# A change to a kernel

A Trainium2 kernel in raw Bass. Each change is traced through the code before it is run; then its result is given, and at the end why.

## The inputs

From the reference program:

~~~python
kernel_name = 'mk_gnn_resnorm_d2_gnn_r32_fd6e8e'
~~~

The reference program's inputs, by name, type and shape:

~~~text
x: float32 [3125, 64]
src: int32 [100000]
dst: int32 [100000]
L0_gnn_W1l: float32 [64, 512]
L0_gnn_W1r: float32 [64, 512]
L0_gnn_att1: float32 [8, 64]
L0_gnn_b1: float32 [64]
L0_gnn_W2l: float32 [64, 256]
L0_gnn_W2r: float32 [64, 256]
L0_gnn_att2: float32 [4, 64]
L0_gnn_b2: float32 [64]
L1_gnn_W1: float32 [64, 256]
L1_gnn_b1: float32 [256]
L1_gnn_W2: float32 [256, 256]
L1_gnn_b2: float32 [256]
L1_gnn_W3: float32 [256, 64]
L1_gnn_b3: float32 [64]
~~~

## The kernel

This version passes the check below. Parts that the changes do not touch are left out, as marked.

~~~python
from contextlib import ExitStack
import concourse.bass as bass
from concourse import mybir
F32 = mybir.dt.float32
BF16 = mybir.dt.bfloat16
F16 = mybir.dt.float16
I32 = mybir.dt.int32
ALU = mybir.AluOpType
ACT = mybir.ActivationFunctionType
AX = mybir.AxisListType
N, D, E = 3125, 64, 100000
HID = 256
SLOPE = 0.2
EPS = 1e-5
T = 125
G = E // T
WN = 32
NW = -(-N // WN)
Q = 4
R = 3
U = -(-(G + NW - 1) // (Q * R)) * R
UT = U * Q
SLOTS = UT * T
QT = Q * T
NT = N // T
TG = 5
BG = 3
BLK = 100
NB = UT // BLK
GQ, GR = 4, 4
GU = G // GQ
KT = G // BLK
CH = 120
BIG = 1.5e38
FAR = 1e4
XW = D + 1
PAD = NW * WN
NQ = 5
CU = Q * NQ
NCH = UT // CU
SL = NQ * T
XR = 6
S3 = 3 * D
AHEAD = (1, 3)
assert UT % CU == 0 and NCH % XR == 3 and BLK % CU == 0 and UT % BLK == 0 and N % T == 0 and E % T == 0 and U % R == 0 and NT % TG == 0 and UT // BLK % BG == 0 and G % BLK == 0 and GU % GR == 0
class Program:
    def __init__(self, ctx):
        self.ctx, self.sems = ctx, {}
class Layer:
    def __init__(self, nm, H, Wl, Wr, att, bias, x_node, x_rows, next_table, next_node, v_d, max_d, norm):
        self.nm, self.H, self.Wl, self.Wr, self.att, self.bias = nm, H, Wl, Wr, att, bias
# ... lines 52 to 83 stand in the diff
    return turn.back((n - q + NQ - 1) // NQ), (q - n) % NQ
class Link:
    def __init__(self, eng, sem):
        self.eng, self.sem, self.n = eng, sem, 0
    def __call__(self, ins):
        self.n += 1
        ins.then_inc(self.sem, 1)
        self.eng.wait_ge(self.sem, self.n)
class Dma:
    def __init__(self, eng, sem):
        self.eng, self.sem, self.n = eng, sem, 0
    def start(self, out, in_, elements=False):
        self.n += 16
        self.eng.dma_start(out, in_, allow_slow_non_contiguous=elements).then_inc(self.sem, 16)
    def wait(self):
        self.eng.wait_ge(self.sem, self.n)
def peeled(eng, count, body):
    body(0, True, False)
    with eng.Fori(1, count - 1) as i:
        body(i, False, False)
    body(count - 1, False, True)
def loop3(eng, body):
    peeled(eng, U // R, body)
def sbuf(nc, ctx, name, shape, dt=F32):
    return ctx.enter_context(nc.sbuf_tensor(name, shape, dt))
def psum(nc, ctx, name, shape=(128, 512)):
    return ctx.enter_context(nc.psum_tensor(name, list(shape), F32))
def semaphore(nc, k, name):
    if name not in k.sems:
        k.sems[name] = (k.ctx if name.startswith(("L", "st_")) else k.passes).enter_context(nc.semaphore(name))
    return k.sems[name]
def clear(nc, sems):
    with nc.Block() as block:
        @block.gpsimd
        def _(pool):
            for sem in sems[0::4]:
                pool.sem_clear(sem)
        @block.vector
        def _(dve):
            for sem in sems[1::4]:
                dve.sem_clear(sem)
        @block.scalar
        def _(act):
            for sem in sems[2::4]:
                act.sem_clear(sem)
        @block.sync
        def _(sp):
            for sem in sems[3::4]:
                sp.sem_clear(sem)
def build_staircase(nc, k, a, ctx0, x0):
    k.ident = sbuf(nc, ctx0, "ident", [128, 128])
    k.node_in_window = sbuf(nc, ctx0, "node_in_window", [T, WN])
    k.dst_local = sbuf(nc, ctx0, "dst_local", [T, UT])
    k.src_idx = sbuf(nc, ctx0, "src_idx", [T, UT], I32)
    k.win_idx = sbuf(nc, ctx0, "win_idx", [BLK, NB], I32)
    k.unit_row = sbuf(nc, ctx0, "unit_row", [128, NCH, CU + 1])
    k.row_idx = sbuf(nc, ctx0, "row_idx", [T, NT], I32)
    k.max_idx = sbuf(nc, ctx0, "max_idx", [T, NT], I32)
    k.pcol = sbuf(nc, ctx0, "pcol", [128, 1])
    k.alone = sbuf(nc, ctx0, "alone", [T, NT])
    with ExitStack() as ctx:
        dg = sbuf(nc, ctx, "dg", [BLK, G // BLK, T], I32)
        gnum_i = sbuf(nc, ctx, "gnum_i", [BLK, G // BLK], I32)
        ucol_i = sbuf(nc, ctx, "ucol_i", [BLK, NB], I32)
        pcol_i = sbuf(nc, ctx, "pcol_i", [128, 1], I32)
        niw_i = sbuf(nc, ctx, "niw_i", [T, WN], I32)
        lastw_i = sbuf(nc, ctx, "lastw_i", [BLK, G // BLK], I32)
        gnum = sbuf(nc, ctx, "gnum", [BLK, G // BLK])
        key = sbuf(nc, ctx, "key", [BLK, G // BLK])
        ucol = sbuf(nc, ctx, "ucol", [BLK, NB])
        key_all = sbuf(nc, ctx, "key_all", [BLK, G])
        cmp = sbuf(nc, ctx, "cmp", [128, UT])
        gcnt = sbuf(nc, ctx, "gcnt", [BLK, NB])
        gidx = sbuf(nc, ctx, "gidx", [BLK, NB], I32)
        wcol = sbuf(nc, ctx, "wcol", [BLK, NB])
        w32 = sbuf(nc, ctx, "w32", [BLK, NB])
        wrow1 = sbuf(nc, ctx, "wrow1", [128, UT + 1])
        wrow = wrow1[:, 1:UT + 1]
# ... lines 162 to 191 left out
        lims = sbuf(nc, ctx, "lims", [2 * NCH, 2, SL])
        pres = sbuf(nc, ctx, "pres", [2 * NCH, 2, SL])
# ... lines 194 to 196 left out
        s = {n: k.setup.enter_context(nc.semaphore("st_" + n)) for n in (
            "load", "iota", "ident0", "ident", "dve", "dve2", "dve3", "store", "transposed", "pad",
            "load2", "sides", "last", "upto2", "node", "keys", "lim", "x_pad", "dloc", "dl0", "row0", "pre", "pre_dma", "below0", "below")}
# ... lines 200 to 202 left out
        with nc.Block() as block:
            @block.sync
            def _(sp):
# ... lines 206 to 213 left out
                st = Dma(sp, s["store"])
# ... lines 215 to 218 left out
                la = Dma(sp, s["last"])
# ... lines 220 to 255 left out
        with nc.Block() as block:
# ... lines 257 to 276 left out
            def _(sp):
                st = Dma(sp, s["store"])
# ... lines 279 to 292 left out
        with nc.Block() as block:
# ... lines 294 to 380 left out
            def _(sp):
                st = Dma(sp, s["store"])
# ... lines 383 to 399 left out
                for j in range(Q):
                    d0.start(k.unit_row[32 * j:32 * j + 8, :, CU],
                             bass.AP(k.dl0_d.tensor, j * NQ, [[0, 8], [CU, NCH]]), elements=True)
# ... lines 403 to 430 left out
def prepare_layer(nc, k, ctx, lay):
# ... lines 432 to 443 left out
    lay.xs = [sbuf(nc, ctx, f"{lay.nm}e_xs{r}", [T, CU, XW]) for r in range(XR)]
    lay.gath = [semaphore(nc, k, f"{lay.nm}e_gath{r}") for r in range(XR)]
# ... lines 446 to 450 left out
    with ExitStack() as tmp:
# ... lines 452 to 477 left out
        with nc.Block() as block:
            @block.sync
            def _(sp):
                list_windows(k, sp, lay, fixed(0))
# ... lines 482 to 493 left out
                load_windows(k, sp, lay, fixed(0))
                ld.wait()
            @block.gpsimd
            def _(pool):
# ... lines 498 to 502 left out
                for r in range(XR):
                    pool.memset(lay.xs[r][:, :, D:XW], 1.0).then_inc(s["ones"], 1)
                pool.wait_ge(s["ones"], XR)
# ... lines 506 to 572 left out
                                  ps_l[0:T, 0:NT * H], ALU.add).then_inc(s["used"], 1)
            @block.tensor
            def _(pe):
                def turn(t):
                    if t >= 2:
                        pe.wait_ge(s["xT_copied"], t - 1)
                    pe.transpose(ps_t[t % 2][:, 0:T], xx[:, t, :], k.ident[0:T, 0:T]).then_inc(s["xT"], 1)
                pe.wait_ge(s["dve"], 1)
                pe.wait_ge(s["xx"], 1)
                turn(0)
                for t in range(NT):
                    if t + 1 < NT:
                        turn(t + 1)
                    pe.wait_ge(s["xT_copied"], t + 1)
                    if t == 0:
                        pe.wait_ge(s["dve"], C + 7)
                    if t >= 2:
                        pe.wait_ge(s["relu"], t - 1)
                    pe.matmul(ps_z[t % 2][0:T, 0:H * D], xxT[t % 3][:], lay.w_abs[:],
                              start=True, stop=True).then_inc(s["z"], 1)
                    pe.matmul(ps_l[0:T, t * H:(t + 1) * H], xxT[t % 3][:], lay.w_lin[:, 0:H],
                              start=True, stop=True).then_inc(s["lin"], 1)
            @block.scalar
            def _(act):
                def copy_xT(t):
                    act.wait_ge(s["xT"], t + 1)
                    if t >= 3:
                        act.wait_ge(s["lin"], t - 2)
                    act.activation(xxT[t % 3][:], ps_t[t % 2][:, 0:T], ACT.Copy).then_inc(s["xT_copied"], 1)
                act.activation(x3[:, :, 0, :], lay.x_node[:], ACT.Copy).then_inc(s["part"], 1)
                act.activation(xx[:, :, D:2 * D], lay.x_node[:], ACT.Copy).then_inc(s["xx"], 1)
                act.wait_ge(s["rest"], 1)
                act.activation(x3[:, :, 1, :], rest[:], ACT.Copy).then_inc(s["part"], 1)
                copy_xT(0)
                for t in range(NT):
                    if t + 1 < NT:
                        copy_xT(t + 1)
                    act.wait_ge(s["z"], t + 1)
                    if t >= 2:
                        act.wait_ge(s["used"], 2 * t - 2)
                    act.activation(rel[:, t % 2, :], ps_z[t % 2][0:T, 0:H * D], ACT.Relu,
                                   scale=1.0 - SLOPE).then_inc(s["relu"], 1)
def edge_pass(nc, k, lay):
    H, C, HV = lay.H, lay.C, lay.HV
    HL = H // HV
    ZR = 2
    NE = 3 * C
    VX = HV * XW
    LAST = NCH + 4
    SCALE = 2 * 128
    with ExitStack() as ctx:
        ph, nm = "e_", lay.nm + "e_"
        dlb = [sbuf(nc, ctx, f"{nm}dlb{r}", [3 * WN, CU * T], BF16) for r in range(3)]
        oht = [sbuf(nc, ctx, f"{nm}oht{r}", [3 * WN, CU * T], BF16) for r in range(2)]
        ohc = [sbuf(nc, ctx, f"{nm}ohc{r}", [T, CU, WN]) for r in range(2)]
        row = [sbuf(nc, ctx, f"{nm}row{r}", [128, CU + 1]) for r in range(2)]
        lim = [sbuf(nc, ctx, f"{nm}lim{r}", [128, SL + 1]) for r in range(3)]
        pre = [sbuf(nc, ctx, f"{nm}pre{r}", [128, SL]) for r in range(3)]
        xT = [sbuf(nc, ctx, f"{nm}xT{r}", [128, QT]) for r in range(5)]
        rl = [sbuf(nc, ctx, f"{nm}rl{r}", [128, QT]) for r in range(NE)]
        f = [sbuf(nc, ctx, f"{nm}f{r}", [128, QT]) for r in range(3)]
        lg = [sbuf(nc, ctx, f"{nm}lg{r}", [128, SL]) for r in range(3)]
        fw = sbuf(nc, ctx, nm + "fw", [128, SL])
        mx = [sbuf(nc, ctx, f"{nm}mx{r}", [128, SL]) for r in range(2)]
        cin = [sbuf(nc, ctx, f"{nm}cin{r}", [128, 1]) for r in range(2)]
        fall = sbuf(nc, ctx, nm + "fall", [128, 2])
        falls = [sbuf(nc, ctx, f"{nm}falls{r}", [128, Q]) for r in range(2)]
        where = [sbuf(nc, ctx, f"{nm}where{r}", [128, HV * 128]) for r in range(2)]
        scl = [sbuf(nc, ctx, f"{nm}scl{r}", [128, HV, Q]) for r in range(2)]
        keep = [sbuf(nc, ctx, f"{nm}keep{r}", [128, HV, Q]) for r in range(2)]
        me = [sbuf(nc, ctx, f"{nm}me{r}", [T, CU, H]) for r in range(2)]
        ae = [sbuf(nc, ctx, f"{nm}ae{r}", [T, CU, H]) for r in range(2)]
        p = [sbuf(nc, ctx, f"{nm}p{r}", [T, NQ, HV, WN, HL]) for r in range(3)]
        acc = [sbuf(nc, ctx, f"{nm}acc{r}", [128, Q, VX]) for r in range(NQ)]
        ps_x = [psum(nc, ctx, f"{nm}ps_x{r}") for r in range(2)]
        ps_z = [psum(nc, ctx, f"{nm}ps_z{r}") for r in range(ZR)]
        ps_l = psum(nc, ctx, nm + "ps_l")
# ... lines 650 to 656 stand in the diff
        xw, wins, ld_x, ld_w = lay.xw, lay.wins, lay.ld_x, lay.ld_w
        ld_d = [semaphore(nc, k, f"{ph}ld_d{r}") for r in range(3)]
        ld_l = [semaphore(nc, k, f"{ph}ld_l{r}") for r in range(3)]
        m_store = [semaphore(nc, k, f"{ph}m_store{r}") for r in range(2)]
        v_store = [semaphore(nc, k, f"{ph}v_store{r}") for r in range(NQ)]
        lay.max_in = semaphore(nc, k, lay.nm + "max_in")
        GB = 16 * CU
        SCANS = Q + 6
        LEFT = 5
        def four(tile, cols):
            return tile[0:T, 0:cols * 128].rearrange("p (i j x) -> p j i x", j=Q, x=128 // Q)[:, :, :, 0:H]
        def units(tile, i0, i1):
            return tile[:].rearrange("p (j i) h -> p j i h", i=NQ)[:, :, i0:i1, :]
        with nc.Block() as block:
            @block.gpsimd
            def _(pool):
                for c in map(fixed, range(lay.ahead, NCH)):
                    if c.after(XR):
                        pool.wait_ge(s["v_ready"], c.val(CU, CU * (1 - XR)))
                    for n in range(CU):
                        u = c.val(CU, n)
                        pool.indirect_dma_start(xs[c.slot(XR)][:, n, 0:D], None, lay.x_rows,
                                                bass.IndirectOffsetOnAxis(k.src_idx[:, u:u + 1], 0)).then_inc(gath[c.slot(XR)], 16)
                for r in range(2):
                    pool.wait_ge(m_store[r], 16 * ((NCH + 1 - r) // 2))
                for i in range(NT):
                    pool.indirect_dma_start(lay.node_max[:, i, :], None, lay.max_d,
                                            bass.IndirectOffsetOnAxis(k.max_idx[:, i:i + 1], 0)).then_inc(lay.max_in, 16)
            @block.sync
            def _(sp):
                sp.wait_ge(s["init"], 8)
                def limits(c):
                    r = c.slot(3)
                    if c.after(3):
                        sp.wait_ge(s["falls_ready"], c.val(1, -2))
                    for j in range(Q):
                        at = c.val(CU * T, j * SL)
                        sp.dma_start(lim[r][32 * j:32 * j + H, 0:SL],
                                     bass.AP(k.lim_d.tensor, at, [[0, H], [1, SL]])).then_inc(ld_l[r], 16)
                        sp.dma_start(pre[r][32 * j:32 * j + H, :],
                                     bass.AP(k.pre_d.tensor, at, [[0, H], [1, SL]])).then_inc(ld_l[r], 16)
                def body(c, q):
                    if q:
                        return
                    r = c.slot(3)
                    if c.there():
                        if c.after(3):
# ... lines 704 to 710 stand in the diff
                        if c.after(3):
                            sp.wait_ge(s["oht_ready"], c.val(1, -2))
                        sp.dma_start(dlb[r][:], bass.AP(k.dloc_d.tensor, c.val(CU * T), [[0, 3 * WN], [1, CU * T]])).then_inc(ld_d[r], 16)
                    b = c.back(1)
                    if c.after(1) and b.there():
                        limits(b)
                    b = c.back(4)
                    if c.after(4) and b.there():
                        sp.wait_ge(s["left"], b.val(LEFT, 2))
                        sp.dma_start(bass.AP(lay.max_d.tensor, b.val(CU * H), [[UT * H, T], [1, CU * H]]),
                                     me[b.slot(2)][:].rearrange("p u h -> p (u h)")).then_inc(m_store[b.slot(2)], 16)
                chunks(sp, LAST, body)
                for r in range(2):
                    sp.wait_ge(m_store[r], 16 * ((NCH + 1 - r) // 2))
            @block.tensor
            def _(pe):
                def turn(c, q):
                    r = c.slot(XR)
                    if q == 0:
                        pe.wait_ge(gath[r], c.uses(XR) * GB)
                        pe.wait_ge(ld_x[c.slot(3)], c.uses(3) * 16 * CU)
# ... lines 732 to 738 stand in the diff
                        pe.transpose(ps[0:D, j * T:(j + 1) * T], xs[r][:, n, 0:D], k.ident[0:T, 0:T])
                    for j in range(Q):
                        n = j * NQ + q
                        ins = pe.matmul(ps[D:128, j * T:(j + 1) * T], xw[c.slot(3)][:, n, :],
                                        oht[c.slot(2)][:, n * T:(n + 1) * T], start=True, stop=True)
                    ins.then_inc(s["x_ready"], 1)
                def project(c, q, part):
                    g = c.slot(XR) * NQ + q
                    if part == 0:
                        pe.wait_ge(s["xT_ready"], c.val(NQ, q + 1))
                    if c.after(1) or C * q + part >= ZR:
                        pe.wait_ge(s["relu_done"], c.val(NQ * C, q * C + part - ZR + 1))
                    pe.matmul(ps_z[(C * g + part) % ZR][:, 0:QT], lay.w_abs[:, part * 128:(part + 1) * 128], xT[q][:],
                              start=True, stop=True).then_inc(s["z_ready"], 1)
                def reduce(c, q):
                    g = c.slot(XR) * NQ + q
                    if c.after(1) or q:
                        pe.wait_ge(s["logit_copied"], c.val(NQ, q))
                    pe.wait_ge(s["combined"], c.val(NQ * (C - 1), (q + 1) * (C - 1)))
                    for j in range(Q):
                        pe.matmul(ps_l[32 * j:32 * j + 32, 0:T], lay.w_lin[:],
                                  xT[q][:, j * T:(j + 1) * T], start=True, stop=False)
                    for j in range(Q):
                        ins = pe.matmul(ps_l[32 * j:32 * j + 32, 0:T], lay.sign_sum[:],
                                        f[g % 3][:, j * T:(j + 1) * T], start=False, stop=True)
                    ins.then_inc(s["logit_ready"], 1)
                def maxima_out(c):
# ... lines 766 to 772 stand in the diff
                def fifth_out(c):
# ... lines 774 to 780 stand in the diff
                        ins = pe.matmul(ps_t[:, SCALE + v * Q:SCALE + (v + 1) * Q], where[c.slot(2)][:, v * 128:(v + 1) * 128],
                                        falls[c.slot(2)][:], start=True, stop=True)
# ... lines 783 to 789 stand in the diff
                def sums(c, q, n):
                    u = Q * q + n
                    st = c.slot(XR) * Q + u // NQ
                    if u % NQ == 0:
                        pe.wait_ge(s["p_ready"], c.val(Q, u // NQ + 1))
                    if n % 2 == 0 and (c.after(1) or u >= 4):
                        pe.wait_ge(s["chain"], c.val(CU, u - 2))
                    for v in range(HV):
                        ins = pe.matmul(ps_v[u // 2 % 2][:, u % 2 * VX + v * XW:u % 2 * VX + (v + 1) * XW],
                                        p[st % 3][:, u % NQ, v, :, :].rearrange("e n h -> e (n h)"),
                                        xs[c.slot(XR)][:, u, :], start=True, stop=True)
                    if n % 2:
                        ins.then_inc(s["v_ready"], 2)
                pe.wait_ge(s["init"], 8)
                def body(c, q):
                    if c.there():
                        turn(c, q)
                    zc, zq = lag(c, q, 1)
                    bc, bq = lag(c, q, 15)
                    rc, rq = lag(c, q, 3)
                    for part in range(4):
                        if part % (4 // C) == 0 and (c.after(1) or q >= 1) and zc.there():
                            project(zc, zq, part // (4 // C))
                        if c.after(3) and bc.there():
                            sums(bc, bq, part)
                    if (c.after(1) or q >= 3) and rc.there():
                        reduce(rc, rq)
                    b = c.back(2)
                    if c.after(2) and b.there():
                        if q == 0:
                            maxima_out(b)
                        if q == 1:
                            fifth_out(b)
                        if q == 2:
                            weights_out(b)
                chunks(pe, LAST, body)
            @block.scalar
            def _(act):
                def copy_xT(c, q):
                    g = c.slot(XR) * NQ + q
                    act.wait_ge(s["x_ready"], c.val(NQ, q + 1))
                    if c.after(1):
                        act.wait_ge(s["logit_ready"], c.val(NQ, q - 4))
                    act.activation(xT[q][:], ps_x[g % 2][:, 0:QT], ACT.Copy).then_inc(s["xT_ready"], 1)
                def relu(c, q, part):
                    n = (c.slot(XR) * NQ + q) * C + part
                    act.wait_ge(s["z_ready"], c.val(NQ * C, q * C + part + 1))
                    if part == 0 and (c.after(1) or q >= 3):
                        act.wait_ge(s["combined"], c.val(NQ * (C - 1), (C - 1) * (q - 2)))
                    act.activation(rl[n % NE][:], ps_z[n % ZR][:, 0:QT], ACT.Relu, scale=1.0 - SLOPE).then_inc(s["relu_done"], 1)
                def copy_logit(c, q):
                    g = c.slot(XR) * NQ + q
                    act.wait_ge(s["logit_ready"], c.val(NQ, q + 1))
                    if q == 0 and c.after(3):
                        act.wait_ge(s["turned"], c.val(3, -6))
                    act.activation(lg[c.slot(3)][:, q * T:(q + 1) * T], ps_l[:, 0:T],
                                   ACT.Copy).then_inc(s["logit_copied"], 1)
                def exponentials(c):
                    act.wait_ge(s["less"], c.val(1, 1))
                    act.activation(lg[c.slot(3)][:], lg[c.slot(3)][:], ACT.Exp).then_inc(s["exp"], 1)
                def leave_maxima(c):
                    act.wait_ge(s["turned"], c.val(3, 1))
                    if c.after(2):
                        act.wait_ge(m_store[c.slot(2)], c.uses(2, 0) * 16)
                    act.activation(units(me[c.slot(2)], 0, 4), four(ps_t, 4), ACT.Copy).then_inc(s["left"], 1)
                def leave_fifth(c):
                    act.wait_ge(s["turned"], c.val(3, 2))
                    if c.after(2):
                        act.wait_ge(s["p_ready"], c.val(Q, -Q))
                        act.wait_ge(s["keep_ready"], c.val(1, -1))
                    fifth = ps_t[0:T, 0:256].rearrange("p (b j x) -> p b j x", b=2, j=Q)
                    act.activation(units(me[c.slot(2)], 4, 5)[:, :, 0, :], fifth[:, 0, :, 0:H], ACT.Copy).then_inc(s["left"], 1)
                    act.activation(units(ae[c.slot(2)], 4, 5)[:, :, 0, :], fifth[:, 1, :, 0:H], ACT.Copy).then_inc(s["left"], 1)
                    act.activation(scl[c.slot(2)][:].rearrange("p v j -> p (v j)"), ps_t[:, SCALE:SCALE + HV * Q],
                                   ACT.Exp).then_inc(s["left"], 1)
                def leave_weights(c):
                    act.wait_ge(s["turned"], c.val(3, 3))
                    act.activation(units(ae[c.slot(2)], 0, 4), four(ps_t, 4), ACT.Copy).then_inc(s["left"], 1)
                def store(c, q):
                    act.wait_ge(s["chain"], c.val(CU, Q * (q + 1)))
                    act.dma_start(bass.AP(lay.v_d.tensor, c.val(CU * WN * H * XW, q * Q * WN * H * XW),
                                          [[VX, 128], [WN * H * XW, Q], [1, VX]]), acc[q][:]).then_inc(v_store[q], 16)
                act.wait_ge(s["init"], 8)
                def body(c, q):
                    lc, lq = lag(c, q, 4)
                    if (c.after(1) or q >= 4) and lc.there():
                        copy_logit(lc, lq)
                    b = c.back(2)
                    if c.after(2) and b.there():
                        if q == 1:
                            leave_maxima(b)
                        if q == 2:
                            leave_fifth(b)
                        if q == 3:
                            leave_weights(b)
                    if c.there():
                        copy_xT(c, q)
                    zc, zq = lag(c, q, 1)
                    if (c.after(1) or q >= 1) and zc.there():
                        for part in range(C):
# ... lines 890 to 899 stand in the diff
            def _(dve):
                def spread_hot(c):
                    if c.after(2):
                        dve.wait_ge(s["x_ready"], c.val(NQ, -NQ))
                    dve.wait_ge(ld_d[c.slot(3)], c.uses(3) * 16)
                    dve.tensor_scalar(oht[c.slot(2)][:], dlb[c.slot(3)][:], lay.oht_node[0:3 * WN, :], None,
                                      ALU.is_equal).then_inc(s["oht_ready"], 1)
                def sum_hot(c):
                    dve.tensor_tensor(ohc[c.slot(2)][:], k.dst_local[:, bass.ds(c.val(CU), CU)].unsqueeze(2).to_broadcast([T, CU, WN]),
                                      k.node_in_window[:].unsqueeze(1).to_broadcast([T, CU, WN]),
                                      ALU.is_equal).then_inc(s["ohc_ready"], 1)
# ... lines 911 to 917 stand in the diff
                    dve.wait_ge(s["relu_done"], c.val(NQ * C, C * q + part + 1))
                    if part == 1 and (c.after(1) or q >= 3):
                        dve.wait_ge(s["logit_ready"], c.val(NQ, q - 2))
                    if part > 1:
                        dve.wait_ge(s["combined"], c.val(NQ * (C - 1), (C - 1) * q + part - 1))
                    dve.scalar_tensor_tensor(out=f[g % 3][:], in0=rl[(C * g + part) % NE][:], scalar=lay.sign[:, part:part + 1],
                                             in1=rl[(C * g) % NE][:] if part == 1 else f[g % 3][:],
                                             op0=ALU.mult, op1=ALU.add).then_inc(s["combined"], 1)
                def scan_done(c, n):
                    return c.val(SCANS, n)
                def forward(c):
                    r = c.slot(3)
                    dve.wait_ge(ld_l[r], c.uses(3) * 128)
                    dve.wait_ge(s["logit_copied"], c.val(NQ, NQ))
                    dve.tensor_tensor_scan(fw[:], lim[r][:, 0:SL], lg[r][:], -BIG, ALU.min, ALU.max).then_inc(s["scan"], 1)
                def carry(c):
                    r = c.slot(3)
                    for j in range(Q):
                        here = slice(32 * j, 32 * j + 32)
                        there = slice(32 * ((j + 1) % Q), 32 * ((j + 1) % Q) + 32)
                        to = cin[c.slot(2) if j < Q - 1 else (c.slot(2) + 1) % 2]
                        dve.wait_ge(s["scan"], scan_done(c, 1 + j))
                        dve.scalar_tensor_tensor(out=to[there, :], in0=pre[r][here, SL - 1:SL], scalar=cin[c.slot(2)][here, :],
                                                 in1=fw[here, SL - 1:SL], op0=ALU.min, op1=ALU.max).then_inc(s["scan"], 1)
                def backward(c):
                    if c.after(2):
                        dve.wait_ge(s["turned"], c.val(3, -4))
                    r, m = c.slot(3), mx[c.slot(2)]
                    dve.wait_ge(s["scan"], scan_done(c, 1 + Q))
                    dve.tensor_tensor_scan(m[:, ::-1], lim[r][:, 1:SL + 1][:, ::-1], fw[:, ::-1], -BIG,
                                           ALU.min, ALU.max).then_inc(s["scan"], 1)
                def maxima(c):
                    m = mx[c.slot(2)]
                    r = c.slot(3)
                    dve.wait_ge(s["scan"], scan_done(c, 2 + Q))
                    dve.scalar_tensor_tensor(out=m[:], in0=pre[r][:], scalar=cin[c.slot(2)][:], in1=m[:],
                                             op0=ALU.min, op1=ALU.max).then_inc(s["scan"], 1)
                def less(c):
                    r, m = c.slot(3), mx[c.slot(2)]
                    dve.wait_ge(s["scan"], scan_done(c, 3 + Q))
                    dve.tensor_tensor(lg[r][:], lg[r][:], m[:], ALU.subtract).then_inc(s["less"], 1)
                def lowering(c):
                    r, m = c.slot(3), mx[c.slot(2)]
                    dve.wait_ge(s["row_ready"], c.val(1, 1))
                    dve.scalar_tensor_tensor(out=where[c.slot(2)][:], in0=lay.node_of[:], scalar=row[c.slot(2)][:, CU:CU + 1],
                                             in1=lay.head_of[:], op0=ALU.is_equal, op1=ALU.mult).then_inc(s["scan"], 1)
                    dve.scalar_tensor_tensor(out=fall[:, 0:1], in0=m[:, 0:1], scalar=cin[c.slot(2)][:], in1=lim[r][:, 0:1],
                                             op0=ALU.subtract, op1=ALU.min).then_inc(s["scan"], 1)
                    dve.wait_ge(s["scan"], scan_done(c, 5 + Q))
                    dve.tensor_scalar(fall[:, 1:2], fall[:, 0:1], 0.0, FAR, ALU.max, ALU.min).then_inc(s["scan"], 1)
                    dve.wait_ge(s["scan"], scan_done(c, 6 + Q))
                    dve.tensor_scalar(falls[c.slot(2)][:], lay.stream[:], fall[:, 1:2], None, ALU.mult).then_inc(s["falls_ready"], 1)
                def keep_scale(c):
                    dve.wait_ge(s["left"], c.val(LEFT, 4))
                    dve.tensor_tensor(keep[c.slot(2)][:], scl[c.slot(2)][:],
                                      row[c.slot(2)][:, 0:CU].rearrange("p (j i) -> p j i", i=NQ)[:, :, 0].unsqueeze(1).to_broadcast([128, HV, Q]),
                                      ALU.mult).then_inc(s["keep_ready"], 1)
                def weigh(c, j):
                    n = c.slot(XR) * Q + j
                    if j == 0:
                        dve.wait_ge(s["left"], c.val(LEFT, LEFT))
                        dve.wait_ge(s["ohc_ready"], c.val(1, 1))
                    if c.after(1) or j >= 3:
                        dve.wait_ge(s["v_ready"], c.val(CU, NQ * (j - 2)))
                    us = slice(j * NQ, (j + 1) * NQ)
                    for v in range(HV):
                        ins = dve.tensor_tensor(p[n % 3][:, :, v, :, :], ohc[c.slot(2)][:, us, :].unsqueeze(3).to_broadcast([T, NQ, WN, HL]),
                                                ae[c.slot(2)][:, us, v::HV].unsqueeze(2).to_broadcast([T, NQ, WN, HL]), ALU.mult)
                    ins.then_inc(s["p_ready"], 1)
                def run(c, q, n):
                    u = Q * q + n
                    to = acc[q][:, n, :]
                    prev = acc[q][:, n - 1, :] if n else acc[(q + NQ - 1) % NQ][:, Q - 1, :]
                    if n == 0 and c.after(1):
                        dve.wait_ge(v_store[q], c.val(16))
                    if u == 0:
                        dve.wait_ge(s["keep_ready"], c.val(1, 1))
                    if u % 2 == 0:
                        dve.wait_ge(s["v_ready"], c.val(CU, u + 2))
                    if c.after(1) or u:
# ... lines 998 to 1008 left out
                dve.memset(acc[NQ - 1][:, Q - 1, :], 0.0).then_inc(s["init"], 1)
                dve.memset(cin[0][:], -BIG).then_inc(s["init"], 1)
                for r in range(3):
                    dve.memset(lim[r][:], -BIG).then_inc(s["init"], 1)
                    dve.memset(pre[r][:], -BIG).then_inc(s["init"], 1)
                dve.wait_ge(s["init"], 8)
                spread_hot(fixed(0))
                def body(c, q):
                    cc, cq = lag(c, q, 2)
                    bc, bq = lag(c, q, 15)
                    mix = (c.after(1) or q >= 2) and cc.there()
                    add = c.after(3) and bc.there()
                    one, two, three = c.back(1), c.back(2), c.back(3)
                    has1 = c.after(1) and one.there()
                    has2 = c.after(2) and two.there()
                    has3 = c.after(3) and three.there()
                    for n in range(Q):
                        if mix and 1 <= n < C:
                            combine(cc, cq, n)
                        if add:
                            run(bc, bq, n)
                        if q == 0 and n == 1 and has3:
                            weigh(three, 1)
                        if q == 0 and n == 3 and has2:
                            lowering(two)
                        if q == 1 and n == 1 and has3:
                            weigh(three, 2)
                        if q == 1 and n == 3 and c.back(-1).there():
                            spread_hot(c.back(-1))
                        if q == 2 and n == 1 and has3:
                            weigh(three, 3)
                        if q == 2 and n == 3 and has2:
                            sum_hot(two)
                            keep_scale(two)
                        if q == 3 and n == 0 and has1:
                            forward(one)
                        if q == 3 and n == 1 and has1:
                            carry(one)
                        if q == 3 and n == 3 and has2:
                            weigh(two, 0)
                        if q == 4 and n == 0 and has1:
                            backward(one)
                        if q == 4 and n == 1 and has1:
                            maxima(one)
                        if q == 4 and n == 2 and has1:
                            less(one)
                        if q == 4 and n == 3 and has1:
                            stage_row(one)
                chunks(dve, LAST, body)
def merge_nodes(nc, k, lay, finish):
    H = lay.H
    CK = H // 2
    with ExitStack() as tmp:
# ... lines 1062 to 1078 left out
        s = {n: semaphore(nc, k, ph + n) for n in (
            "load", "coef", "weighted", "exp", "agg", "turned", "copied", "proj", "mean", "back", "out", "fin", "finb", "store")}
        gather = [semaphore(nc, k, f"{nm}gather{g}") for g in range(NT // TG)]
        with nc.Block() as block:
# ... lines 1083 to 1165 left out
            def _(pe):
                pe.wait_ge(s["load"], 48)
                def turn(t):
# ... lines 1169 to 1181 left out
                turn(0)
                for t in range(NT):
                    if t + 1 < NT:
                        turn(t + 1)
# ... lines 1186 to 1195 left out
        with nc.Block() as block:
# ... lines 1197 to 1205 left out
            def _(sp):
                sp.wait_ge(s["fin"], lay.fin_steps)
                sp.dma_start(lay.next_table.rearrange("(p t) d -> p t d", t=NT), lay.next_node[:]).then_inc(s["store"], 16)
                sp.wait_ge(s["store"], 16)
# ... lines 1210 to 1222 left out
def neighbour_sums(nc, k, a, table, x_node):
# ... lines 1224 to 1227 left out
    PU = Q * TURNS
# ... lines 1229 to 1238 left out
    with ExitStack() as octx:
# ... lines 1240 to 1381 left out
        with ExitStack() as ctx:
# ... lines 1383 to 1403 left out
            with nc.Block() as block:
# ... lines 1405 to 1415 left out
                def _(sp):
# ... lines 1417 to 1428 left out
                    def load_rows(b):
                        last = min((b + 1) * BLK, PU) // Q
                        for p in range(PQ):
                            sp.wait_ge(p_stored[p], 16 * (-(-(last - p) // PQ)))
# ... lines 1433 to 1561 left out
def dense_layers(nc, k, a, out, x_node):
    KC = HID // 128
    BW = 500
    with ExitStack() as tmp:
# ... lines 1566 to 1583 left out
        s = {n: semaphore(nc, k, nm + n) for n in (
            "load", "agg", "added", "turned", "copied", "product", "relu", "mm3", "out", "fin", "finb", "store")}
# ... lines 1586 to 1589 left out
        with nc.Block() as block:
            @block.sync
            def _(sp):
# ... lines 1593 to 1601 left out
                st = Dma(sp, s["store"])
# ... lines 1603 to 1628 left out
            def _(pe):
                def turn(t):
# ... lines 1631 to 1636 left out
                for layer, b in steps:
                    n0, w = blocks[b]
                    if layer == 1:
                        while turned * T < n0 + w:
                            turn(turned)
# ... lines 1642 to 1761 left out
~~~

## The check

Each version is built for the chip and then run in the instruction-level simulator with its race detector on. The run must end, and the outputs must be finite and agree with the reference within bounds. A version can fail by a data race, a semaphore race, a deadlock, NaN or inf, wrong values, a read of memory that it has not written, or a refusal by the build. The simulator fills memory that was never written with NaN and refuses most reads of bytes that still belong to an earlier tile.

## Change 1, to the kernel above

~~~diff
--- before.py
+++ after.py
@@ -52,32 +52,24 @@
         self.x_node, self.x_rows, self.next_table, self.next_node = x_node, x_rows, next_table, next_node
         self.v_d, self.max_d, self.norm, self.ahead = v_d, max_d, norm, AHEAD[1 if norm else 0]
 class Turn:
-    def __init__(self, chunk, turn, w0, w, number):
-        self.chunk, self.turn, self.w0, self.w, self.number = chunk, turn, w0, w, number
+    def __init__(self, number):
+        self.number = number
     def back(self, n):
-        return Turn(self.chunk, self.turn, self.w0, self.w - n, None if self.number is None else self.number - n)
+        return Turn(self.number - n)
     def val(self, each, more=0):
-        return self.chunk * each + ((self.w - self.w0) * each + more)
+        return self.number * each + more
     def slot(self, ring):
-        return self.w % ring
+        return self.number % ring
     def uses(self, ring, more=1):
-        return self.turn * (XR // ring) + (self.w // ring - self.w0 * (XR // ring) + more)
+        return self.number // ring + more
     def there(self):
-        return self.number is None or 0 <= self.number < NCH
+        return 0 <= self.number < NCH
     def after(self, n):
-        return self.number is None or self.number >= n
+        return self.number >= n
 def fixed(c):
-    return Turn(c, c // XR + c % XR, c % XR, c % XR, c)
+    return Turn(c)
 def chunks(eng, last, body):
-    for c in range(XR):
-        for q in range(NQ):
-            body(fixed(c), q)
-    with eng.Fori(1, NCH // XR) as i:
-        for w in range(XR):
-            turn = Turn(eng.snap(i * XR + w), eng.snap(i + w), w, w, None)
-            for q in range(NQ):
-                body(turn, q)
-    for c in range(NCH // XR * XR, last):
+    for c in range(last):
         for q in range(NQ):
             body(fixed(c), q)
 def lag(turn, q, n):
@@ -650,7 +642,7 @@
         ps_t = psum(nc, ctx, nm + "ps_t")
         ps_v = [psum(nc, ctx, f"{nm}ps_v{r}") for r in range(2)]
         s = {n: semaphore(nc, k, ph + n) for n in (
-            "init", "sp_step", "pe_step", "dve_step", "x_ready", "xT_ready", "z_ready", "relu_done", "combined",
+            "init", "x_ready", "xT_ready", "z_ready", "relu_done", "combined",
             "logit_ready", "logit_copied", "oht_ready", "ohc_ready", "row_ready", "scan", "less", "falls_ready", "exp", "turned",
             "left", "keep_ready", "p_ready", "v_ready", "chain")}
         xs, gath = lay.xs, lay.gath
@@ -704,7 +696,6 @@
                             sp.wait_ge(s["x_ready"], c.val(NQ, -2 * NQ))
                         if c.after(1):
                             sp.wait_ge(ld_w[c.slot(2)], c.uses(2) * 16)
-                            sp.sem_inc(s["sp_step"], 1)
                             load_windows(k, sp, lay, c)
                         if c.back(-1).there():
                             list_windows(k, sp, lay, c.back(-1))
@@ -732,7 +723,6 @@
                         pe.wait_ge(s["oht_ready"], c.val(1, 1))
                     if c.after(1) or q >= 2:
                         pe.wait_ge(s["xT_ready"], c.val(NQ, q - 1))
-                    pe.sem_inc(s["pe_step"], 1)
                     ps = ps_x[(c.slot(2) * NQ + q) % 2]
                     for j in range(Q):
                         n = j * NQ + q
@@ -766,7 +756,6 @@
                     if c.after(1):
                         pe.wait_ge(s["left"], c.val(LEFT))
                     pe.wait_ge(s["less"], c.val(1, 1))
-                    pe.sem_inc(s["pe_step"], 1)
                     for i in range(4):
                         ins = pe.transpose(ps_t[0:T, i * 128:(i + 1) * 128], mx[c.slot(2)][:, i * T:(i + 1) * T], k.ident[:])
                     ins.then_inc(s["turned"], 1)
@@ -774,7 +763,6 @@
                     pe.wait_ge(s["left"], c.val(LEFT, 1))
                     pe.wait_ge(s["exp"], c.val(1, 1))
                     pe.wait_ge(s["falls_ready"], c.val(1, 1))
-                    pe.sem_inc(s["pe_step"], 1)
                     pe.transpose(ps_t[0:T, 0:128], mx[c.slot(2)][:, 4 * T:SL], k.ident[:])
                     pe.transpose(ps_t[0:T, 128:256], lg[c.slot(3)][:, 4 * T:SL], k.ident[:])
                     for v in range(HV):
@@ -783,7 +771,6 @@
                     ins.then_inc(s["turned"], 1)
                 def weights_out(c):
                     pe.wait_ge(s["left"], c.val(LEFT, 4))
-                    pe.sem_inc(s["pe_step"], 1)
                     for i in range(4):
                         ins = pe.transpose(ps_t[0:T, i * 128:(i + 1) * 128], lg[c.slot(3)][:, i * T:(i + 1) * T], k.ident[:])
                     ins.then_inc(s["turned"], 1)
@@ -890,10 +877,11 @@
                             relu(zc, zq, part)
                     if c.after(2) and b.there() and q == 0:
                         exponentials(b)
-                    vc, vq = lag(c, q, 16)
-                    if (c.after(4) or c.after(3) and q) and vc.there():
+                    vc, vq = lag(c, q, 17)
+                    if (c.after(4) or c.after(3) and q >= 2) and vc.there():
                         store(vc, vq)
                 chunks(act, LAST, body)
+                store(fixed(NCH - 1), NQ - 1)
                 for q in range(NQ):
                     act.wait_ge(v_store[q], 16 * NCH)
             @block.vector
@@ -911,7 +899,6 @@
                 def stage_row(c):
                     if c.after(2):
                         dve.wait_ge(s["chain"], c.val(CU, -CU))
-                        dve.sem_inc(s["dve_step"], 1)
                     dve.tensor_copy(row[c.slot(2)][:], k.unit_row[:, bass.ds(c.val(1), 1), :].rearrange("p c s -> p (c s)")).then_inc(s["row_ready"], 1)
                 def combine(c, q, part):
                     g = c.slot(XR) * NQ + q
~~~

### Trace

1. Diff in order.
 - `Turn`, `fixed` and `chunks`: plain integer chunk numbers, and the `Fori` is unrolled. This feeds every `val`, `slot`, `uses`, `there` and `after`.
 - The `s` table drops `sp_step`, `pe_step` and `dve_step`.
 - SP body: one `sem_inc` on `sp_step` goes.
 - PE `turn`, `maxima_out`, `fifth_out`, `weights_out`: the `pe_step` increments go.
 - ACT body: the store lag goes from 16 to 17, the guard becomes `q >= 2`, and `store(fixed(NCH - 1), NQ - 1)` is added after `chunks`. This touches `acc`, `lay.v_d`, `v_store`, `chain`.
 - DVE `stage_row`: the `dve_step` increment goes.

2. Constants. G = 800, NW = 98, and U = ceil(897/12)*3 = 225. UT = 900, CU = 20, NCH = 45, LAST = 49. Old `chunks` ran 0..5, then i = 1..6 (chunks 6..41), then 42..48. The new one runs 0..48, the same 49 bodies.

3. Do the counts of `Turn` agree? Take c = 7, ring 3. Old: turn = 1+1 = 2, w = w0 = 1, so uses = 2*2 + (0 - 2 + 1) = 3. New: 7//3 + 1 = 3. For c = 6 with `back(1)`, the old slot(6) was -1 % 6 = 5 and the new one is 5. For c = 44, ring 2, the new value is 23; the old was turn = 7+2 = 9, w = w0 = 2, so 27 + (1 - 6 + 1) = 23. These agree.

4. `after` on a moved-back turn was always true in the old loop. Now it tests the real number. The smallest chunk formerly in the loop is 6, and `back(4)` gives 2. The helpers reached by `back(4)` are the m_store DMA on SP and `store`, and neither calls `after` inside. `back(3)` gives 3, where `sums`, `run` and `weigh` ask only `after(1)`: true. `back(2)` gives 4, asked for at most 2. `limits` and `copy_logit` see 5, asked for 3: true. No wait is lost through this.

5. Step semaphores. The printed code has no wait on `sp_step`, `pe_step` or `dve_step`. Every real wait beside a removed increment stays, among them: in `turn`, the `oht_ready` and `xT_ready` waits; in `fifth_out`, `left`, `exp` and `falls_ready`; in `stage_row`, the wait on `chain`. Since nothing waits on them, the removed increments carried no cross-engine order, so nothing that was ordered by them is lost. The bodies of `load_windows` and `list_windows` are not printed; the printed lines give no sign that they use the removed fields of `Turn`.

6. Store lag, first trips. `lag` returns `turn.back((n - q + 4)//5), (q - n) % 5`. With n = 17: q = 0 gives back 4, row 3; q = 1 gives back 20//5 = 4, row -16 % 5 = 4; q = 2 gives back 19//5 = 3, row 0; q = 4 gives back 3, row 2. At c = 3 the guard admits q = 2, 3, 4: stores (0,0), (0,1), (0,2). At c = 4, q = 0 and 1 give (0,3) and (0,4), then (1,0). No store is skipped.

7. Could the later store block DVE? `run(1,0,0)` is traced at DVE body (4,0) and waits `v_store[0]` >= 16, fed by ACT at body (3,2). The run it stores, (0,0), is traced at (3,0) with lag 15. Reuse of `acc[q]` is lag 20, so 3 positions remain between store and reuse. ACT at (3,2) waits on DVE work from no later than that area. No cycle arises here.

8. Middle trip: c = 20. q = 0 gives (16,3), q = 1 (16,4), q = 2 (17,0), q = 3 (17,1), q = 4 (17,2). Each store waits `chain` for `c.val(CU, Q*(q+1))`, so `acc[q]` is complete. Next chunk's `run(c+1,q,0)` waits `v_store[q]` at 16*(c+1), so the DMAs of a given `v_store[q]` are one at a time.

9. Last trips. Is the tail store outside `chunks` needed? At c = 48, q = 0: back 4 = 44, row 3, `there()` true, giving store(44,3). At q = 1: back 4 = 44, row 4, `c.after(4)` true, 44 < 45, so store(44,4) is issued inside `chunks`. At q = 2: back 3 = 45, not there. So chunk 44's fifth row is already out when `chunks` ends.

10. Then `store(fixed(NCH - 1), NQ - 1)` issues store(44,4) again. Its only wait is `chain` >= 44*20 + 20 = 900, which the first copy had already met. Between the two there is no wait on `v_store[4]`, and bodies q = 2..4 of c = 48 do nothing in ACT (lc, zc and vc are not there, b = 46 is not there). The two DMAs therefore start back to back.

11. What do they touch? Both read `acc[4][:]`, harmless together. Both write `lay.v_d` at offset `44*CU*WN*H*XW + 4*Q*WN*H*XW` with the same pattern, the same bytes of DRAM. The Trainium skill's DMA page, under two DMAs through the same engine, says neither the queue nor the engine orders their writes; only waiting on the first's completion semaphore does. No such wait exists, so this is a write against write that nothing orders. The bytes are equal in value, so wrong values would not follow from it alone.

12. Semaphore side. `v_store[4]` receives 46 increments of 16 = 736, while the closing wait is 16*45 = 720. With two DMAs in flight on one semaphore, 720 can be filled by a mix of both. The same page warns of exactly this sharing. The wait also leaves one DMA possibly outstanding when the block ends. That is a semaphore race too, but its wait is reached after both DMAs have been issued, behind the waits on `v_store[0..3]`.

13. Ranking. The unrolling, the removed step increments and the later lag close. The duplicated last store is certain on every schedule. The overlapping DRAM writes arise as the second DMA is issued, ahead of the ambiguous wait on `v_store[4]`. The forecast is a data race first, with a semaphore race as the near alternative if the detector treats the queue's two writes as ordered.

Verdict before the run: it fails with a data race (chance of passing: 9 in 100).

### Result

The version failed with a data race.

~~~text
RaceCondition: Single-core race (core 0)
WRITE(L1_v_d) without proper synchronization with prior op WRITE(L1_v_d) that updates e_v_store4 to 720, but this WRITE only waited on e_v_store4 >= 704. Both are SDMA packets (numbered per (queue, engine) ring, over the whole run, in the order their producers registered them): prior is packets on HWDGE queue of Activation (qActDynamicHW) engines 0,1,2,3,4,5,6,7,8,9,10,11,12,13,14,15 (#224 on engine 0); current is packets on HWDGE queue of Activation (qActDynamicHW) engines 0,1,2,3,4,5,6,7,8,9,10,11,12,13,14,15 (#225 on engine 0): same ring (engine 0), but no packet from #224 up to (not includ [cut]
Prior Instruction I-31199 : ACT DMACopy wait:S[e_chain]>=900 out=[dt.float32@L1_v_d_set+14909440:[[130, 128], [16640, 4], [1, 130]]] in=[dt.float32@L1_e_acc4_set:[[520, 128], [130, 4], [1, 130]]] queue=qActDynamicHW mode=Copy oob_is_err=True cce_op=AluOpType.bypass single_packet=False ant_dge_precooked=True  update:S[e_v_store4]+=16
Current Instruction I-31201 : ACT DMACopy wait:S[e_chain]>=900 out=[dt.float32@L1_v_d_set+14909440:[[130, 128], [16640, 4], [1, 130]]] in=[dt.float32@L1_e_acc4_set:[[520, 128], [130, 4], [1, 130]]] queue=qActDynamicHW mode=Copy oob_is_err=True cce_op=AluOpType.bypass single_packet=False ant_dge_precooked=True  update:S[e_v_store4]+=16
~~~

## Trying a fix

Steps 9 and 10 already found it: `store(fixed(NCH - 1), NQ - 1)` repeats `store(44,4)`. Prior I-31199 updates `e_v_store4` to 720; current I-31201 waited only for 704 and writes the same `L1_v_d` offset 14909440. The repair must issue that store once.

~~~diff
--- before.py
+++ after.py
@@ -882,5 +882,4 @@
                         store(vc, vq)
                 chunks(act, LAST, body)
-                store(fixed(NCH - 1), NQ - 1)
                 for q in range(NQ):
                     act.wait_ge(v_store[q], 16 * NCH)
~~~

With the tail call gone, the lag of 17 still issues every row once: from (0,0) at chunk 3, q = 2, to (44,4) at chunk 48, q = 1. `v_store[4]` ends at 45 * 16 = 720, which the closing wait counts in full. The store still precedes reuse of `acc[q]` by three positions. What remains is the risk of a later fault, in the second layer or an unprinted helper, that the first stop hid; it looks small. Chance of passing: 90 in 100.

The patched version passed the check.

The pass confirms that the remaining stores and waits suffice for the check; the patched version was not run on a chip. The patch cures the fault: each row is stored once, and `v_store[4]` ends at the 720 that the closing wait asks for. It gives up only the redundant tail call, and keeps the unrolled `chunks`, the removed step increments and the lag of 17. No other printed place repeats a store.

## Why change 1 failed

The deciding rule, stated by the Trainium skill's DMA page, is that one ring does not order two writes; a wait on the first one's completion does. Before the change no such wait was needed after the last row: with a lag of 16, `chunks` issued store(44,4) once, at c = 48, q = 0, and no tail call followed.

Equal bytes from an unchanged `acc` make the overlap itself benign. A chip could still be harmed: the duplicate lifts the total to 736, so the closing wait for 720 can be met by mixed engine completions. Then some data may not have landed, or a copy may still be reading `acc`, when the block ends (not run).

The trace in hindsight. The forecast of a data race was right. Steps 9 to 11 decided it, and they hold. The result settles step 13's doubt: the checker did not treat the two back-to-back writes on the Activation queue's ring as ordered. Step 12's second fault, 46 increments against a closing wait for 45, is not reported by the message; the patched version lacks it. Step 5 rested partly on the bodies of `load_windows` and `list_windows`, which are left out; the patched version retains those changes and passed.

To carry over. When a store's lag in a software pipeline is changed and a tail store is added, compute which item the last loop trips already issue, and compare the number of increments with the closing wait.
